# A change to a kernel

A Trainium2 kernel in Tile. Each change is traced through the code before it is run; then its result is given, and at the end why.

## The inputs

The reference program's inputs, by name, type and shape:

~~~text
x: float32 [6250, 256]
src: int32 [100000]
dst: int32 [100000]
edge_weight: float32 [100000]
L0_gnn_W0: float32 [256, 256]
L0_gnn_b0: float32 [256]
L0_gnn_g0: float32 [256]
L0_gnn_beta0: float32 [256]
L0_gnn_W1: float32 [256, 256]
L0_gnn_b1: float32 [256]
L0_gnn_g1: float32 [256]
L0_gnn_beta1: float32 [256]
L0_ffn_Wr: float32 [256, 8]
L0_ffn_br: float32 [8]
L0_ffn_ln_g: float32 [8, 256]
L0_ffn_ln_b: float32 [8, 256]
L0_ffn_W1: float32 [8, 256, 1024]
L0_ffn_b1: float32 [8, 1024]
L0_ffn_W2: float32 [8, 1024, 256]
L0_ffn_b2: float32 [8, 256]
L1_gnn_W_self: float32 [256, 256]
L1_gnn_b_self: float32 [256]
L1_gnn_W_msg: float32 [256, 256]
L1_gnn_b_msg: float32 [256]
L1_gnn_ln_gamma: float32 [256]
L1_gnn_ln_beta: float32 [256]
L1_ffn_attention_mask: float32 [8, 1, 1, 512]
L1_ffn_wr: float32 [256, 1]
L1_ffn_br: float32 [1]
L1_ffn_w1: float32 [256, 1024]
L1_ffn_b1: float32 [1024]
L1_ffn_w2: float32 [1024, 256]
L1_ffn_b2: float32 [256]
~~~

## The kernel

This version passes the check below. Parts that the changes do not touch are left out, as marked.

~~~python
from contextlib import ExitStack
import concourse.bass as bass
import concourse.tile as tile
from concourse import mybir
F32 = mybir.dt.float32
F16 = mybir.dt.float16
I32 = mybir.dt.int32
AF = mybir.ActivationFunctionType
OP = mybir.AluOpType
AX = mybir.AxisListType
PSUM = bass.MemoryType.PSUM
N = 6250
D = 256
E = 100000
P = 128
NB = 49
NPAD = NB * P
SB = 256
NI = 25
R = 18
NR = (E + R - 1) // R
JG = 7
NJG = NB // JG
IC = NI * R
SX = 16.0
SW = 64.0
EPS = 1e-5
FAR = 16384
NE = 8
HID = 1024
TB = 256
REG = NPAD + TB
NBLK = 56
ROW = 2 * D + 8
NPERM = NE * REG + TB
WC1 = 2 * 2 * HID + 16
WCOL = WC1 + 8 * 2 * D + D
C2 = (E + P - 1) // P
KK = N // 2 - 1
SMB = 11
LEAD = 7
# ... lines 42 to 47 stand in the diff
def bc_rows(ap, n):
    return bass.AP(tensor=ap.tensor, offset=ap.offset, ap=[[0, n], [1, ap.shape[1]]])
class K:
    def __init__(self, ctx, tc, A):
        self.ctx, self.tc, self.nc, self.A = ctx, tc, tc.nc, A
    def pool(self, name, bufs=1, psum=False):
        if psum:
            return self.tc.tile_pool(name=name, bufs=bufs, space=PSUM)
        return self.tc.tile_pool(name=name, bufs=bufs)
    def consts(self):
        nc = self.nc
        cp = self.cp = self.ctx.enter_context(self.pool("cp"))
        wk = self.ctx.enter_context(self.pool("cwk"))
        def iota(name, shape, pattern, base, cm, dt):
            f = cp.tile(shape, F32, name=name + "f")
            nc.gpsimd.iota(f, pattern=pattern, base=base, channel_multiplier=cm,
                           allow_small_or_imprecise_dtypes=True)
            if dt == F32:
                return f
            h = cp.tile(shape, F16, name=name)
            nc.vector.tensor_copy(h, f)
            return h
        self.pidx = iota("pidx", [P, 1], [[0, 1]], 0, 1, F32)
        jp = iota("jp", [P, P], [[1, P]], 0, -1, F32)
        self.jblk = iota("jblk", [P, NB], [[1, NB]], 0, 0, F32)
        self.iotaB = iota("iotaB", [P, NBLK], [[1, NBLK]], 0, 0, F32)
        self.iotaS = iota("iotaS", [P, SB], [[1, SB]], 0, 0, F16)
        self.identf = cp.tile([P, P], F32, name="identf")
        nc.vector.tensor_scalar(self.identf, jp, 0.0, None, op0=OP.is_equal)
        self.ident = cp.tile([P, P], F16, name="ident")
        nc.vector.tensor_scalar(self.ident, jp, 0.0, None, op0=OP.is_equal)
        self.stri = cp.tile([P, P], F16, name="stri")
        nc.vector.tensor_scalar(self.stri, jp, 0.0, None, op0=OP.is_gt)
        self.ltf = cp.tile([P, P], F32, name="ltf")
        nc.vector.tensor_scalar(self.ltf, jp, 0.0, None, op0=OP.is_lt)
        self.ones = cp.tile([P, P], F16, name="ones")
        nc.vector.memset(self.ones, 1.0)
        self.mhalf = cp.tile([P, 16], F32, name="mhalf")
        nc.vector.memset(self.mhalf, -0.5)
    def rsqrt(self, out, var, n, eps, scale=1.0):
        nc = self.nc
        t = self.wk.tile([P, n], F32, name=f"rs{n}")
        s2 = 1.0 / (scale * scale)
        nc.vector.tensor_scalar(t, var, s2, eps * s2, op0=OP.mult, op1=OP.add)
        nc.gpsimd.tensor_tensor(out, t, self.mhalf[:, :n], op=OP.pow)
    def norm0(self):
        nc, tc = self.nc, self.tc
        self.X0F = tc.dram_tile([NPAD, D], F32, name="X0F")
        self.wk = self.wk0
        G = JG
        for g in range(NB // G):
            xb = self.wk.tile([P, G, D], F32, name="xb", bufs=2)
            nc.sync.dma_start(xb, self.A["x"][g * G * P:(g + 1) * G * P, :].rearrange("(c p) f -> p c f", p=P))
            st = self.wk.tile([P, G, 6], F32, name="st0")
            mv = self.wk.tile([P, G, 2], F32, name="mv0")
            for c in range(G):
                nc.vector.bn_stats(st[:, c, :], xb[:, c, :])
                nc.vector.bn_aggr(mv[:, c, :], st[:, c, :])
            rs = self.wk.tile([P, G], F32, name="rs0")
            self.rsqrt(rs, mv[:, :, 1], G, EPS, SX)
            nm = self.wk.tile([P, G], F32, name="nm0")
            nc.vector.scalar_tensor_tensor(nm, mv[:, :, 0], -1.0, rs, op0=OP.mult, op1=OP.mult)
            xf = self.wk.tile([P, G, D], F32, name="xf", bufs=2)
            for c in range(G):
                nc.scalar.activation(xf[:, c, :], xb[:, c, :], AF.Identity, bias=nm[:, c:c + 1], scale=rs[:, c:c + 1])
            hs = self.x0hl[:, g * G:(g + 1) * G, :]
            nc.vector.tensor_copy(hs[:, :, 0:D], xf)
            nc.vector.tensor_sub(hs[:, :, D:2 * D], xf, hs[:, :, 0:D])
            nc.sync.dma_start(self.X0F[g * G * P:(g + 1) * G * P, :].rearrange("(c p) f -> p c f", p=P), xf)
        nc.vector.memset(self.x0hl[:, :, 2 * D:2 * D + 1], 1.0)
    def windows(self, pool, ps):
        nc, A = self.nc, self.A
        NH = A["heads"].shape[1]
        hi = pool.tile([P, NH], I32, name="hi")
        nc.sync.dma_start(hi, A["heads"])
        hf = pool.tile([P, NH], F32, name="hf")
        nc.vector.tensor_copy(hf, hi)
        edge = pool.tile([P, NB], F32, name="edge")
        nc.vector.tensor_scalar(edge, self.jblk, float(P), None, op0=OP.mult)
        cm = pool.tile([P, NB, NH], F32, name="cm")
        nc.vector.tensor_tensor(cm, bc(hf[:, None, :], [P, NB, NH]), bc(edge[:, :, None], [P, NB, NH]), op=OP.is_lt)
# ... lines 129 to 142 left out
    def bucket_consts(self, pool):
        nc = self.nc
        def iota(name, shape, pattern, base):
            f = pool.tile(shape, F32, name=name + "f", tag="iof")
            nc.gpsimd.iota(f, pattern=pattern, base=base, channel_multiplier=0, allow_small_or_imprecise_dtypes=True)
# ... lines 148 to 152 left out
    def buckets(self, pool, ps, g):
        nc = self.nc
        js = slice(g * JG, (g + 1) * JG)
# ... lines 156 to 160 left out
        sl = pool.tile([P, JG, R], F16, name="sl")
        nc.vector.scalar_tensor_tensor(sl, ti, -256.0, src, op0=OP.mult, op1=OP.add)
# ... lines 163 to 166 left out
        nc.vector.tensor_tensor(v, tj, bc(self.jblk[:, js, None], [P, JG, R]), op=OP.is_equal)
# ... lines 168 to 170 left out
        full = [P, JG, NI, R]
        nc.vector.tensor_tensor(B, bc(sb[:, :, None, :], full), bc(self.iotaI[:, None], full), op=OP.is_equal)
        BS = pool.tile([P, JG, 2 * NI, R], F16, name="BS")
        nc.vector.tensor_tensor(BS[:, :, 0:NI], B, bc(sl[:, :, None, :], full), op=OP.mult)
        nc.vector.tensor_tensor(BS[:, :, NI:2 * NI], B, bc(dl[:, :, None, :], full), op=OP.mult)
        po = ps.tile([P, JG, 2 * NI], F32, name="po")
        for t in range(JG):
# ... lines 178 to 188 left out
            nc.vector.tensor_tensor(oh, bc(rk[:, None, :], [P, P, R]), self.iotaL, op=OP.is_equal)
# ... lines 190 to 205 left out
    def split(self, out_hi, out_lo, src, scale, tmp):
        nc = self.nc
        nc.vector.tensor_scalar(out_hi, src, scale, None, op0=OP.mult)
        nc.vector.scalar_tensor_tensor(out_lo, src, scale, out_hi, op0=OP.mult, op1=OP.subtract)
# ... lines 210 to 240 left out
    def mp_pools(self, ctx, b=False):
# ... lines 242 to 244 left out
        self.px = ctx.enter_context(self.pool("px", 1, True))
        self.wa = ctx.enter_context(self.pool("wa", 3))
        self.wp = ctx.enter_context(self.pool("wp", 2))
    def p4_pools(self, ctx):
        self.pa = ctx.enter_context(self.pool("pa", 2, True))
        self.p4 = ctx.enter_context(self.pool("p4", 1, True))
        self.px = ctx.enter_context(self.pool("px4", 1, True))
        self.pf = ctx.enter_context(self.pool("pf", 2, True))
        self.py = ctx.enter_context(self.pool("py", 1, True))
        self.wr = ctx.enter_context(self.pool("wr", 1))
        self.w4 = ctx.enter_context(self.pool("w4", 1))
    def build(self, i, g):
        nc = self.nc
        js = slice(g * JG, (g + 1) * JG)
        d = self.wa.tile([P, P, JG], F16, name="dm")
        nc.vector.tensor_tensor(d, bc(self.slD[:, i, None, js], [P, P, JG]), self.iotaD, op=OP.is_equal)
        at = self.wa.tile([P, JG, SB], F16, name="at")
        for t in range(JG):
            if t % 2 == 0:
                p = self.pt.tile([P, 2, SB], F32, name="pa")
            s = self.wa.tile([P, SB], F16, name="sm", bufs=SMB)
            nc.vector.tensor_scalar(s, self.iotaS, self.slS[:, i, g * JG + t:g * JG + t + 1], None, op0=OP.is_equal)
            nc.tensor.matmul(p[:, t % 2, :], d[:, :, t], s, start=True, stop=True)
            if t % 2 or t == JG - 1:
                nc.scalar.copy(at[:, t - t % 2:t + 1, :], p[:, 0:t % 2 + 1, :])
            if t == JG - 1:
                nc.sync.dma_start(self.AT[i, :, js, :], at)
            yield at
    def apply(self, i, j, at, xhl, extra, acc):
        nc = self.nc
        for h in range(2):
            w = at[:, j % JG, h * P:(h + 1) * P]
# ... lines 277 to 287 left out
    def tr(self, uh):
        nc = self.nc
        pT = self.px.tile([P, 2, 2, P], F16, name="pT")
# ... lines 291 to 298 left out
    def linear(self, uT, W, brow):
        nc = self.nc
        ph = self.px.tile([P, D], F32, name="ph")
        nc.tensor.matmul(ph, self.ones, brow, start=True, stop=False)
        for k in range(2):
            for a, b in ((0, 0), (0, 1), (1, 0)):
                nc.tensor.matmul(ph, uT[:, a, k, :], W[:, k, b, :], start=False, stop=(k == 1 and a == 1))
        return ph
    def stats(self, ph, eps):
# ... lines 308 to 310 left out
        nc.vector.bn_stats(st, ph)
# ... lines 312 to 315 left out
    def spread(self, todo, n, gen, slots):
        for k in slots:
            todo.setdefault(n + k, []).append(gen)
    def run_todo(self, todo, n=None):
        for m in (sorted(todo) if n is None else [n]):
            for f in todo.pop(m, []):
                next(f, None)
    SLOTS_A = (-12, 9, 11, 13, 15, 17, 26, 28, 30, 32, 35)
    SLOTS_B = (-12, 1, 2, 6, 7, 11, 13, 14, 16, 17, 20, 21, 23, 24, 27, 30, 31, 33, 36, 38, 40, 43, 45)
    def layer_a(self):
        ats = {}
        def builds():
            for i in range(NI):
                for g in range(NJG):
                    for at in self.build(i, g):
                        ats[i, g] = at
                        yield
        b = builds()
        for _ in range(LEAD):
            next(b, None)
        prep = self.prep_experts()
        todo = {}
        for n in range(NI * NB):
            i, j = divmod(n, NB)
            if j == 0:
                acc = [self.pu.tile([P, D + 2], F32, name=f"acc{h}") for h in range(2)]
                for h in range(2):
                    if 2 * i + h < NB:
                        self.spread(todo, n + NB + 15 * h, self.post_a(2 * i + h, acc[h]), self.SLOTS_A)
            next(b, None)
            self.apply(i, j, ats[i, j // JG], self.x0hl, 1, acc)
            self.run_todo(todo, n)
            if n > 2 * NB and n % 8 == 0:
                next(prep, None)
        self.run_todo(todo)
        for _ in prep:
            pass
    def layer_b(self):
        nc = self.nc
        ats = {}
        def load(m):
            if m < NI * NJG:
                i, g = divmod(m, NJG)
                at = self.wa.tile([P, JG, SB], F16, name="at2", bufs=5)
                nc.sync.dma_start(at, self.AT[i, :, g * JG:(g + 1) * JG, :])
                ats[i, g] = at
        for m in range(4):
            load(m)
        todo = {}
        for n in range(NI * NB):
            i, j = divmod(n, NB)
            if j == 0:
                acc = [self.pu.tile([P, D + 2], F32, name=f"acc{h}") for h in range(2)]
                for h in range(2):
                    if 2 * i + h < NB:
                        self.spread(todo, n + NB + 24 * h, self.post_b(2 * i + h, acc[h]), self.SLOTS_B)
# ... lines 372 to 374 left out
            self.run_todo(todo, n)
        self.run_todo(todo)
    def post_a(self, blk, acc):
# ... lines 378 to 394 left out
        ph = self.linear(uT, self.W0, self.b0)
        yield
        t, mv = self.stats(ph, EPS * (SX * SW) ** 2)
        yield
        rs = wp.tile([P, 1], F32, name="rs")
        nc.gpsimd.tensor_tensor(rs, t, self.mhalf[:, :1], op=OP.pow)
        yield
        hn = wp.tile([P, D], F32, name="hn")
        nc.vector.tensor_scalar(hn, ph, mv[:, 0:1], rs, op0=OP.subtract, op1=OP.mult)
        yield
        nc.gpsimd.tensor_mul(hn, hn, self.g0)
        nc.gpsimd.tensor_add(hn, hn, self.be0)
        yield
        hh = wp.tile([P, D], F32, name="h")
        nc.scalar.activation(hh, hn, AF.Silu)
        nc.scalar.activation(self.x1hl[:, blk, 0:D], hh, AF.Copy, scale=SX)
        hs = wp.tile([P, D], F32, name="hs")
        nc.scalar.activation(hs, hh, AF.Copy, scale=SX)
        nc.gpsimd.tensor_sub(self.x1hl[:, blk, D:2 * D], hs, self.x1hl[:, blk, 0:D])
        nc.sync.dma_start(self.H1F[blk * P:(blk + 1) * P, :], hs)
    def post_b(self, blk, acc):
        nc, wp = self.nc, self.wp
        rows = slice(blk * P, (blk + 1) * P)
# ... lines 418 to 431 left out
        ph = self.linear(uT, self.W1, self.b1)
        yield
        t, mv = self.stats(ph, EPS * (SX * SW) ** 2)
        yield
        rs = wp.tile([P, 1], F32, name="rs")
        nc.gpsimd.tensor_tensor(rs, t, self.mhalf[:, :1], op=OP.pow)
        yield
        hn = wp.tile([P, D], F32, name="hn")
        nc.vector.tensor_scalar(hn, ph, mv[:, 0:1], rs, op0=OP.subtract, op1=OP.mult)
        yield
        nc.gpsimd.tensor_mul(hn, hn, self.g1)
        nc.gpsimd.tensor_add(hn, hn, self.be1)
        yield
        hh = wp.tile([P, D], F32, name="h")
        nc.scalar.activation(hh, hn, AF.Silu)
# ... lines 447 to 453 left out
        rs = wp.tile([P, 1], F32, name="rs")
        nc.gpsimd.tensor_tensor(rs, t, self.mhalf[:, :1], op=OP.pow)
        yield
        nm = wp.tile([P, 1], F32, name="nm")
        nc.vector.scalar_tensor_tensor(nm, mv[:, 0:1], -1.0, rs, op0=OP.mult, op1=OP.mult)
        xt = wp.tile([P, D], F32, name="xt")
        nc.scalar.activation(xt, x1, AF.Identity, bias=nm, scale=rs)
        yield
        t, mv = self.stats(xt, EPS)
        rs = wp.tile([P, 1], F32, name="rs")
        nc.gpsimd.tensor_tensor(rs, t, self.mhalf[:, :1], op=OP.pow)
        yield
        pX = self.px.tile([P, 2, P], F32, name="pX")
# ... lines 467 to 472 left out
        nc.vector.tensor_scalar(rs2, rs, SX, None, op0=OP.mult)
# ... lines 474 to 478 left out
        pr = self.px.tile([P, 24], F32, name="pr")
# ... lines 480 to 482 left out
        rf = wp.tile([P, ROW // 2], F32, name="row", bufs=3)
# ... lines 484 to 495 left out
        nc.vector.tensor_tensor(oh, bc(e2[:, :, None], [P, 2, 8]), bc(self.jblk[:, None, 0:8], [P, 2, 8]), op=OP.is_equal)
# ... lines 497 to 509 left out
        nc.vector.tensor_tensor(oh, oh, bc(t8[:, None, :], [P, 2, 8]), op=OP.mult)
        pf = wp.tile([P, 2], F32, name="pf")
        nc.vector.tensor_reduce(pf, oh, op=OP.add, axis=AX.X)
        pi = wp.tile([P, 2], I32, name="pi", bufs=3)
# ... lines 514 to 519 left out
        for k in range(2):
# ... lines 521 to 523 left out
            self.scat.append(st)
        yield
    def expert_bias(self, pool, ps):
        nc, A = self.nc, self.A
        lb = pool.tile([P, NE, 2], F32, name="elb", bufs=1)
        nc.sync.dma_start(lb, A["elb"])
        b1 = pool.tile([P, NE, 8], F32, name="eb1", bufs=1)
        nc.sync.dma_start(b1, A["eb1"])
        bo = pool.tile([P, NE, 8], F32, name="ebo", bufs=1)
# ... lines 533 to 535 left out
        for e in range(NE):
            f = pool.tile([P, 2, HID], F32, name="ebw", bufs=2)
            nc.sync.dma_start(f, A["ew1"][e].rearrange("(k p) h -> p k h", p=P))
            pb = ps.tile([P, 8], F32, name="pb", bufs=1)
# ... lines 540 to 546 left out
    def prep_experts(self):
# ... lines 548 to 553 left out
        for e in range(NE):
            for k in range(2):
# ... lines 556 to 560 left out
                nc.vector.scalar_tensor_tensor(h[:, 1], f, gs[:, e, k:k + 1], h[:, 0], op0=OP.mult, op1=OP.subtract)
# ... lines 562 to 572 left out
    def block_map(self, pool, ps):
# ... lines 574 to 592 left out
        full = [P, NBLK, 8]
        ge = pool.tile(full, F32, name="ge")
        nc.vector.tensor_tensor(ge, bc(self.iotaB[:, :, None], full), bc(cu[:, None, :], full), op=OP.is_ge)
        eb = pool.tile([P, NBLK], F32, name="eb")
        nc.vector.tensor_reduce(eb, ge, op=OP.add, axis=AX.X)
        nc.vector.tensor_tensor(ge, ge, bc(nb[:, None, :], full), op=OP.mult)
# ... lines 599 to 616 left out
    def experts(self):
        nc, tc = self.nc, self.tc
        W, XR, XT, HH, IDX, WT = {}, {}, {}, {}, {}, {}
        def load(b):
# ... lines 621 to 624 left out
            XR[b] = self.wx.tile([P, 2, ROW // 2], F32, name="xrw", bufs=4)
            nc.sync.dma_start(XR[b], self.PERM[bass.ds(r, TB), :].rearrange("(m p) c -> p m c", p=P))
            for n, (o, m) in enumerate(((0, WC1), (WC1, WCOL))):
                w = self.wx.tile([P, (m - o) // 2], F32, name=f"wt{n}", bufs=3)
                W[b, n] = w.bitcast(F16)
                nc.sync.dma_start(w, self.WPK[bass.ds(e, 1), :, o // 2:m // 2].rearrange("e p c -> p (e c)"))
        def turn(b):
# ... lines 632 to 641 left out
            XT[b] = self.wx.tile([P, 2, 2, TB], F16, name="xT", bufs=2)
# ... lines 643 to 649 left out
            WT[b] = self.wx.tile([P, 2], F32, name="wtok", bufs=3)
# ... lines 651 to 655 left out
            IDX[b] = self.wx.tile([P, 2], I32, name="ti", bufs=3)
            nc.vector.tensor_scalar(IDX[b], z, -1.0, None, op0=OP.add)
        def hidden(b):
            w = W[b, 0]
            bias = w[:, 4 * HID:WC1].bitcast(F32)
            HH[b] = self.wx.tile([P, 2, 8, TB], F16, name="hh", bufs=2)
            for c in range(0, 8, 2):
                ph = self.ph.tile([P, 2, TB], F32, name="ph")
                hf = self.wx.tile([P, 2, TB], F32, name="hf", bufs=3)
                for d in range(2):
                    n = 0
                    for k in range(2):
                        for a, q in ((0, 0), (0, 1), (1, 0)):
                            o = (k * 2 + q) * HID + (c + d) * P
                            nc.tensor.matmul(ph[:, d, :], w[:, o:o + P], XT[b][:, a, k, :], start=(n == 0), stop=(n == 5))
                            n += 1
                for d in range(2):
                    nc.scalar.activation(hf[:, d, :], ph[:, d, :], AF.Gelu, bias=bias[:, c + d:c + d + 1],
                                         scale=1.0 / (SX * SW))
                nc.vector.tensor_copy(HH[b][:, 0, c:c + 2, :], hf)
                nc.vector.tensor_sub(HH[b][:, 1, c:c + 2, :], hf, HH[b][:, 0, c:c + 2, :])
        def out(b):
            w, hh = W[b, 1], HH[b]
            for m in range(2):
                py = self.py.tile([P, D], F32, name="py")
# ... lines 681 to 686 left out
                y = self.wx.tile([P, D], F32, name="yo", bufs=4)
# ... lines 688 to 695 left out
        for b in range(NBLK + 1):
            if b < NBLK:
# ... lines 698 to 700 left out
                next(prep, None)
            if b:
                out(b - 1)
        for _ in prep:
            pass
    def prep4(self):
# ... lines 707 to 720 left out
        self.gam, self.bet = self.vec(b4, "gam"), self.vec(b4, "bet")
        self.wrv, self.brv = self.vec(b4, "wrv"), self.vec(b4, "brv")
# ... lines 723 to 725 left out
        self.b_sm = self.row2(b4, tw, ["bself", "bmsg"], SX * SW)
# ... lines 727 to 732 left out
        nc.vector.tensor_scalar(self.Wm, f, SW / SU, None, op0=OP.mult)
        self.Ws = b4.tile([P, 2, 2, D], F16, name="Ws")
        self.F1 = b4.tile([P, 2, 2, HID], F16, name="F1")
        self.F2 = b4.tile([P, 8, 2, D], F16, name="F2")
        for src, dst, k, c in [("wst", self.Ws, 2, 2)] + [("fw1", self.F1, 2, 1)] + [("fw2", self.F2, 8, 4)]:
            w = A[src].rearrange("(k p) n -> p k n", p=P)
            for o in range(0, k, c):
                f = tw.tile([P, c, w.shape[2]], F32, name=f"f{src}")
                nc.sync.dma_start(f, w[:, o:o + c, :])
                yield
                self.split(dst[:, o:o + c, 0], dst[:, o:o + c, 1], f, SW, None)
                yield
        f = tw.tile([P, P, OT], F32, name="iof")
        nc.gpsimd.iota(f, pattern=[[1, P], [0, OT]], base=0, channel_multiplier=0, allow_small_or_imprecise_dtypes=True)
        self.iotaO = b4.tile([P, P, OT], F16, name="iotaO")
        nc.vector.tensor_copy(self.iotaO, f)
        self.ws = b4.tile([P, NB], F32, name="ws")
        self.mask = b4.tile([P, NB], F32, name="mask")
    def norm2(self):
        nc = self.nc
        self.wk = self.w2
        for g in range(NB // JG):
            rows = slice(g * JG * P, (g + 1) * JG * P)
            xb = self.w2.tile([P, JG, D], F32, name="xb2", bufs=3)
            nc.sync.dma_start(xb, self.X1F[rows, :].rearrange("(c p) f -> p c f", p=P))
            st = self.w2.tile([P, JG, 6], F32, name="st2")
            mv = self.w2.tile([P, JG, 2], F32, name="mv2")
            for c in range(JG):
                nc.vector.bn_stats(st[:, c, :], xb[:, c, :])
                nc.vector.bn_aggr(mv[:, c, :], st[:, c, :])
            rs = self.w2.tile([P, JG], F32, name="rs2")
            self.rsqrt(rs, mv[:, :, 1], JG, EPS, SX)
            nm = self.w2.tile([P, JG], F32, name="nm2")
            nc.vector.scalar_tensor_tensor(nm, mv[:, :, 0], -1.0, rs, op0=OP.mult, op1=OP.mult)
            xf = self.w2.tile([P, JG, D], F32, name="xf2", bufs=2)
            for c in range(JG):
                nc.scalar.activation(xf[:, c, :], xb[:, c, :], AF.Identity, bias=nm[:, c:c + 1], scale=rs[:, c:c + 1])
            nc.scalar.dma_start(self.XN2[rows, :].rearrange("(c p) f -> p c f", p=P), xf)
    @staticmethod
    def chunk_range(j):
        import math
        per = E * P / N
        def slack(m):
            t = min(max(m * P / N, 0.0), 1.0)
            return 4.2 * math.sqrt(E * t * (1 - t)) + 32
        lo = max(0, math.floor((per * j - slack(j)) / P))
        hi = min(C2, math.ceil((per * (j + 1) + slack(j + 1)) / P))
        return lo, hi
    def flag2(self, pool, ps):
        nc = self.nc
        rng = [self.chunk_range(j) for j in range(NB)]
        lo = pool.tile([P, C2], F32, name="clo")
        hi = pool.tile([P, C2], F32, name="chi")
        runs = []
        for c in range(C2):
            js = [j for j in range(NB) if rng[j][0] <= c < rng[j][1]]
            v = (js[0] * P, (js[-1] + 1) * P)
            assert js == list(range(js[0], js[-1] + 1))
            if runs and runs[-1][2] == v:
                runs[-1][1] = c + 1
            else:
                runs.append([c, c + 1, v])
        for a, b, v in runs:
            nc.gpsimd.memset(lo[:, a:b], float(v[0]))
            nc.gpsimd.memset(hi[:, a:b], float(v[1]))
        pad = pool.tile([P, C2], F32, name="cpad")
        nc.vector.tensor_scalar(pad, self.dstf, float(FAR), None, op0=OP.is_equal)
        nc.vector.tensor_tensor(lo, self.dstf, lo, op=OP.is_ge)
        nc.vector.tensor_tensor(hi, self.dstf, hi, op=OP.is_lt)
        nc.vector.tensor_mul(lo, lo, hi)
        nc.vector.tensor_add(lo, lo, pad)
        c = pool.tile([P, 1], F32, name="fc2")
        nc.vector.tensor_reduce(c, lo, op=OP.add, axis=AX.X)
        ch = pool.tile([P, 1], F16, name="fh2")
        nc.vector.tensor_copy(ch, c)
        pf = ps.tile([P, 1], F32, name="pc")
        nc.tensor.matmul(pf, self.ones, ch, start=True, stop=True)
        self.fl2 = self.cp.tile([P, 1], I32, name="fl2")
        nc.vector.tensor_scalar(self.fl2, pf, float(C2 * P), None, op0=OP.is_equal)
    def rsq(self, out, v, n):
# ... lines 813 to 833 stand in the diff
                if q == 0:
                    gen = self.group(G)
                    next(gen)
                u = self.w4.tile([P, D], F32, name="u4", bufs=2)
                nc.sync.dma_start(u, agg[j * P:(j + 1) * P, 0:D])
                nc.vector.tensor_scalar(u, u, SU, None, op0=OP.mult)
                for _ in self.post2(G, q, u):
                    pass
                if q == G["n"] - 1:
                    for _ in gen:
                        pass
            return
        rng = [self.chunk_range(j) for j in range(NB)]
        raw, ring, todo = {}, {}, {}
        nxt = [0, 0]
        def gathers(upto):
            while nxt[0] < min(upto, C2):
                c = nxt[0]
                raw[c] = self.wr.tile([P, D], F32, name="raw", bufs=RAW)
                nc.gpsimd.indirect_dma_start(out=raw[c], out_offset=None, in_=self.XN2,
                                             in_offset=bass.IndirectOffsetOnAxis(ap=self.srci[:, c:c + 1], axis=0))
                nxt[0] += 1
        def weighted(upto):
            while nxt[1] < min(upto, C2):
                c = nxt[1]
                gathers(c + RAW)
                t, w, f = self.wr.tile([P, 2, D], F16, name="rows", bufs=RING), self.w8[:, c:c + 1], raw.pop(c)
                nc.scalar.activation(t[:, 0, :], f, AF.Copy, scale=w)
                nc.vector.scalar_tensor_tensor(t[:, 1, :], f, w, t[:, 0, :], op0=OP.mult, op1=OP.subtract)
                ring[c] = t
                nxt[1] += 1
        hot = {}
        def onehots():
            for j in range(NB):
                lo, hi = rng[j]
                dr = self.w4.tile([P, 32], F16, name="dr", bufs=3)
# ... lines 870 to 884 stand in the diff
                gen = self.group(G)
                next(gen)
            lo, hi = rng[j]
# ... lines 888 to 921 stand in the diff
        u = agg
        if len(agg.shape) == 3:
            t = w4.tile([P, D], F32, name="t4")
# ... lines 925 to 931 stand in the diff
        for k in range(2):
            for a in range(2):
# ... lines 934 to 945 stand in the diff
            for a, b in ((0, 0), (0, 1), (1, 0)):
# ... lines 947 to 956 stand in the diff
        G["ph"] = self.p4.tile([P, 4, D], F32, name="ph4")
        G["st"] = w4.tile([P, 4, 6], F32, name="st4")
# ... lines 959 to 1026 stand in the diff
            pf = self.pf.tile([P, 4 * P], F32, name="pf4")
            m = 0
            for k in range(2):
                for a, b in ((0, 0), (0, 1), (1, 0)):
# ... lines 1031 to 1042 stand in the diff
            for c in range(8):
# ... lines 1044 to 1055 stand in the diff
        last = self.ws[:, NB - 1:NB]
        v = pool.tile([P, 1], F32, name="sv")
        nc.vector.tensor_scalar(v, self.pidx, float(N - (NB - 1) * P), None, op0=OP.is_lt)
        nb = pool.tile([P, 1], F32, name="snb")
        nc.vector.tensor_scalar(nb, v, -big, big, op0=OP.mult, op1=OP.add)
        nc.vector.tensor_mul(last, last, v)
        nc.vector.tensor_add(last, last, nb)
        key = pool.tile([P, 1], I32, name="skey")
        nc.vector.memset(key, 0)
        i16 = pool.tile([P, 15], I32, name="si16")
        nc.gpsimd.iota(i16, pattern=[[1, 15]], base=1, channel_multiplier=0)
        full = [P, 15, NB]
        def to_float(bits, key, n):
            s = pool.tile([P, n], I32, name=f"sb{n}")
            nc.vector.tensor_scalar(s, key, 31, -1, op0=OP.arith_shift_right, op1=OP.bitwise_xor)
            nc.vector.tensor_scalar(s, s, -2 ** 31, None, op0=OP.bitwise_or)
            nc.vector.tensor_tensor(bits, s, key, op=OP.bitwise_xor)
        for r in range(8):
            sh = 28 - 4 * r
            cand = pool.tile([P, 15], I32, name="scand")
            nc.vector.tensor_scalar(cand, i16, sh, None, op0=OP.logical_shift_left)
            nc.vector.tensor_tensor(cand, cand, bc(key, [P, 15]), op=OP.bitwise_or)
            th = pool.tile([P, 15], I32, name="sth")
            to_float(th, cand, 15)
            cm = pool.tile(full, F16, name="scm")
            nc.vector.tensor_tensor(cm, bc(self.ws[:, None, :], full), bc(th.bitcast(F32)[:, :, None], full), op=OP.is_ge)
            ct = pool.tile([P, 15], F16, name="sct")
            with nc.allow_low_precision(reason="counts up to 49 are exact"):
                nc.vector.tensor_reduce(ct, cm, op=OP.add, axis=AX.X)
            pc = ps.tile([P, 64], F32, name="pc")
            nc.tensor.matmul(pc[:, 0:15], self.ones, ct, start=True, stop=True)
            ok = pool.tile([P, 15], F32, name="sok")
            nc.vector.tensor_scalar(ok, pc[:, 0:15], float(KK), None, op0=OP.is_ge)
            m = pool.tile([P, 1], F32, name="sm")
            nc.vector.tensor_reduce(m, ok, op=OP.add, axis=AX.X)
            mi = pool.tile([P, 1], I32, name="smi")
            nc.vector.tensor_copy(mi, m)
            nc.vector.tensor_scalar(mi, mi, sh, None, op0=OP.logical_shift_left)
            nc.vector.tensor_tensor(key, key, mi, op=OP.bitwise_or)
        tb = pool.tile([P, 1], I32, name="stb")
        to_float(tb, key, 1)
        t = tb.bitcast(F32)
        gt = pool.tile([P, NB], F32, name="sgt")
        nc.vector.tensor_scalar(gt, self.ws, t, None, op0=OP.is_gt)
        eq = pool.tile([P, NB], F16, name="seq")
        nc.vector.tensor_scalar(eq, self.ws, t, None, op0=OP.is_equal)
        c1 = pool.tile([P, 1], F32, name="sc1")
        nc.vector.tensor_reduce(c1, gt, op=OP.add, axis=AX.X)
        c2 = pool.tile([P, 1], F16, name="sc2")
        nc.vector.tensor_copy(c2, c1)
        pc = ps.tile([P, 64], F32, name="pc")
        nc.tensor.matmul(pc[:, 63:64], self.ones, c2, start=True, stop=True)
        need = pool.tile([P, 1], F32, name="sneed")
        nc.vector.tensor_scalar(need, pc[:, 63:64], -1.0, float(KK), op0=OP.mult, op1=OP.add)
        pe = ps.tile([P, 64], F32, name="pc")
        nc.tensor.matmul(pe[:, 0:NB], self.ones, eq, start=True, stop=True)
        one = pool.tile([P, NB], F32, name="sone")
        nc.vector.memset(one, 1.0)
        inc = pool.tile([P, NB], F32, name="sinc")
        nc.vector.tensor_tensor_scan(inc, one, pe[:, 0:NB], 0.0, OP.mult, OP.add)
        nc.vector.tensor_tensor(inc, inc, pe[:, 0:NB], op=OP.subtract)
        pr = ps.tile([P, 64], F32, name="pc")
        nc.tensor.matmul(pr[:, 0:NB], self.stri, eq, start=True, stop=True)
        nc.vector.tensor_tensor(inc, inc, pr[:, 0:NB], op=OP.add)
        ok = pool.tile([P, NB], F32, name="sok2")
        nc.vector.tensor_scalar(ok, inc, need, None, op0=OP.is_lt)
        nc.vector.tensor_mul(ok, ok, eq)
        nc.vector.tensor_add(self.mask, gt, ok)
    def finish(self, pool, out):
        nc = self.nc
        for b in range(NB):
            o = pool.tile([P, D], F32, name="of", bufs=6)
            nc.vector.scalar_tensor_tensor(o, self.yw[:, b, :], self.mask[:, b:b + 1], self.base[:, b, :],
                                           op0=OP.mult, op1=OP.add)
            n = min(P, N - b * P)
            (nc.sync if b % 2 else nc.scalar).dma_start(out[b * P:b * P + n, :], o[0:n, :])
    def slow_agg(self, row, col, table, weighted):
        nc, tc = self.nc, self.tc
        with self.pool("sl", 1) as q, self.pool("slp", 1, True) as ps:
            z = q.tile([P, 10, 260], F32, name="z")
# ... lines 1136 to 1176 left out
    def slow_posts(self, post):
        for b in range(NB):
            acc = self.wp.tile([P, D + 1], F32, name="sacc")
            self.nc.sync.dma_start(acc, self.AGG[b * P:(b + 1) * P, 0:D + 1])
            for _ in post(b, acc):
                pass
def body(tc, A):
    with ExitStack() as ctx:
# ... lines 1185 to 1199 left out
        with ExitStack() as c1:
# ... lines 1201 to 1212 left out
            with k.pool("tw") as tw:
                k.W0 = k.lin_weights(big, tw, "w0t", SW)
                k.W1 = k.lin_weights(big, tw, "w1t", SW)
                k.b0 = k.row2(big, tw, ["b0"], SX * SW)
                k.b1 = k.row2(big, tw, ["b1"], SX * SW)
                k.g0, k.be0, k.g1, k.be1 = (k.vec(big, n) for n in ("g0", "be0", "g1", "be1"))
                f = tw.tile([P, P, JG], F32, name="idf")
                nc.gpsimd.iota(f, pattern=[[1, P], [0, JG]], base=1, channel_multiplier=0,
# ... lines 1221 to 1243 left out
            with k.pool("bx1") as bx1:
# ... lines 1245 to 1253 left out
                with cmp.Else(), ExitStack() as c2:
# ... lines 1255 to 1258 left out
                    for _ in k.prep_experts():
# ... lines 1260 to 1273 left out
        with ExitStack() as c1:
            b4 = k.b4 = c1.enter_context(k.pool("b4"))
            with ExitStack() as c2:
# ... lines 1277 to 1279 left out
                nc.gpsimd.iota(k.trash2, pattern=[[P, 2]], base=NPAD + 1, channel_multiplier=1,
                               allow_small_or_imprecise_dtypes=True)
                k.pt = c2.enter_context(k.pool("ptx", 1, True))
                k.ph = c2.enter_context(k.pool("phx", 4, True))
# ... lines 1284 to 1289 left out
            k.base = b4.tile([P, NB, D], F32, name="base")
# ... lines 1291 to 1307 left out
def layout(inputs):
# ... lines 1309 to 1315 left out
    dw = np.concatenate([dst, np.full(pad, FAR, dst.dtype)]).reshape(NR, R)
    win = np.concatenate([sw, dw], 1)
    tail = np.concatenate([np.zeros((P, R), src.dtype), np.full((P, R), FAR, dst.dtype)], 1)
    a["win"] = np.concatenate([win, tail], 0)
    nh = -(-NR // P)
    a["heads"] = np.concatenate([dw[:, 0], np.full(nh * P - NR, FAR, dst.dtype)]).reshape(P, nh)
# ... lines 1322 to 1324 left out
    for n in ("b0", "g0", "b1", "g1"):
# ... lines 1326 to 1333 left out
    fl = lambda t, v, n: np.concatenate([t, np.full(n - E, v, t.dtype)])
# ... lines 1335 to 1341 left out
    a["gam"], a["bet"] = g("L1_gnn_ln_gamma")[None], g("L1_gnn_ln_beta")[None]
    a["wrv"], a["brv"] = np.ascontiguousarray(g("L1_ffn_wr").T), g("L1_ffn_br")[None]
# ... lines 1344 to 1347 left out
def kernel(**inputs):
    import numpy as _np
    import concourse.bacc as _bacc
    from concourse.bass_utils import run_bass_kernel_spmd as _run
# ... lines 1352 to 1362 left out
~~~

## The check

Each version is built for the chip and then run in the instruction-level simulator with its race detector on. The run must end, and the outputs must be finite and agree with the reference within bounds. A version can fail by a data race, a semaphore race, a deadlock, NaN or inf, wrong values, a read of memory that it has not written, or a refusal by the build. The simulator fills memory that was never written with NaN and refuses most reads of bytes that still belong to an earlier tile. Tile gives a tile its slot at its first write; tiles of one tag take their slots in the order in which the code first writes them, while other ready work may be reordered; a deadlock over slots is found when the kernel is built.

## Change 1, to the kernel above

~~~diff
--- before.py
+++ after.py
@@ -42,6 +42,7 @@
 OT = 8
 RING = 44
 RAW = 10
+HOTS = 2
 SU = 8.0
 def bc(ap, shape):
     return ap.to_broadcast(shape)
@@ -813,21 +814,38 @@
         nc = self.nc
         i = self.w4.tile([P, n], I32, name=f"rqi{n}")
         nc.vector.tensor_scalar(i, v.bitcast(I32), 1, None, op0=OP.arith_shift_right)
+        yield 1
         nc.vector.tensor_scalar(i, i, -1.0, float(0x5F3759DF), op0=OP.mult, op1=OP.add)
+        nc.vector.tensor_scalar(v, v, -0.5, None, op0=OP.mult)
+        yield 1
         y = i.bitcast(F32)
         s = self.w4.tile([P, n], F32, name=f"rqs{n}")
         for _ in range(4):
             nc.vector.tensor_mul(s, y, y)
+            yield 1
             nc.vector.tensor_mul(s, s, v)
-            nc.vector.tensor_scalar(s, s, -0.5, 1.5, op0=OP.mult, op1=OP.add)
-            nc.vector.tensor_mul(out, y, s)
+            yield 1
+            nc.vector.scalar_tensor_tensor(out, s, 1.5, y, op0=OP.add, op1=OP.mult)
+            yield 1
             y = out
+    def acquire(self, name):
+        while name in self.locks:
+            yield 1
+        self.locks.add(name)
+    def at(self, todo, n, gen):
+        todo.setdefault(n, []).append(gen)
+    def tick(self, todo, n):
+        for gen in todo.pop(n, []):
+            d = next(gen, None)
+            if d:
+                self.at(todo, n + d, gen)
     GS = [4] * 12 + [1]
     def part4(self, agg=None):
         nc = self.nc
+        self.locks = set()
         blocks = []
         for g, n in enumerate(self.GS):
-            G = {"g": g, "n": n, "b0": sum(self.GS[:g])}
+            G = {"g": g, "n": n, "done": 0, "b0": sum(self.GS[:g])}
             blocks += [(G, q) for q in range(n)]
         if agg is not None:
             for j, (G, q) in enumerate(blocks):
@@ -870,15 +888,15 @@
                 nc.vector.tensor_scalar(dr[:, 0:hi - lo], self.dstf[:, lo:hi], float(-P * j), None, op0=OP.add)
                 for c0 in range(lo, hi, OT):
                     T = min(OT, hi - c0)
-                    d = self.w4.tile([P, P, OT], F16, name="d4", bufs=3)
+                    d = self.w4.tile([P, P, OT], F16, name="d4", bufs=HOTS + 2)
                     nc.vector.tensor_tensor(d[:, :, 0:T], bc(dr[:, None, c0 - lo:c0 - lo + T], [P, P, T]),
                                             self.iotaO[:, :, 0:T], op=OP.is_equal)
                     hot[j, c0] = d
                     yield
         hots = onehots()
-        next(hots)
+        for _ in range(HOTS):
+            next(hots)
         n = 0
-        busy = 0
         weighted(rng[0][1])
         for j, (G, q) in enumerate(blocks):
             if q == 0:
@@ -888,34 +906,26 @@
             nhi = rng[j + 1][1] if j + 1 < NB else C2
             pa = self.pa.tile([P, 2, D], F32, name="pa4")
             end = n + hi - lo
-            self.spread(todo, end, self.post2(G, q, pa), self.SLOTS_P)
+            self.at(todo, end - 6, self.post2(G, q, pa))
             if q == G["n"] - 1:
-                t = end + self.SLOTS_P[-1] + 1
-                sl = [t + k for k in self.SLOTS_G]
-                t = max(sl[-1] + 3, busy)
-                z = (G["n"] + 1) // 2
-                sl += [t + 2 * k for k in range(2 * z)]
-                t = sl[-1] + 2
-                sl += [t + 4 * k for k in range(8 + 2 * G["n"])]
-                busy = sl[-1] + 1
-                self.spread(todo, 0, gen, sl)
+                self.at(todo, end + 12, gen)
             for c in range(lo, hi):
                 if (c - lo) % OT == 0:
                     next(hots, None)
                     d = hot.pop((j, c))
                 weighted(hi + -(-(nhi - hi) * (c - lo + 1) // (hi - lo)))
                 nc.tensor.matmul(pa, d[:, :, (c - lo) % OT], ring[c], start=(c == lo), stop=(c == hi - 1))
-                self.run_todo(todo, n)
+                self.tick(todo, n)
                 n += 1
-        self.run_todo(todo)
-    SLOTS_P = (-6, 2, 4, 7, 12, 17)
-    SLOTS_G = (-8, 0, 1, 3, 6, 9, 14, 18, 20, 22)
+        while todo:
+            self.tick(todo, n)
+            n += 1
     def post2(self, G, q, agg):
         nc, w4 = self.nc, self.w4
         j = G["b0"] + q
         x = w4.tile([P, D], F32, name="xn4", bufs=2)
         nc.sync.dma_start(x, self.XN2[j * P:(j + 1) * P, :])
-        yield
+        yield 8
         xh = w4.tile([P, 2, D], F16, name="xh4")
         nc.scalar.copy(xh[:, 0, :], x)
         nc.vector.tensor_sub(xh[:, 1, :], x, xh[:, 0, :])
@@ -925,7 +935,8 @@
             nc.scalar.copy(t, agg[:, 0, :])
             u = w4.tile([P, D], F32, name="u4", bufs=2)
             nc.vector.tensor_tensor(u, t, agg[:, 1, :], op=OP.add)
-        yield
+        yield 2
+        yield from self.acquire("px")
         pT = self.px.tile([P, 2 * D], F32, name="pT")
         px = pT[:, 0:D].bitcast(F16).rearrange("p (a k c) -> p a k c", a=2, k=2)
         pu = pT[:, D:2 * D].rearrange("p (k c) -> p k c", k=2)
@@ -934,12 +945,15 @@
                 nc.tensor.transpose(px[:, a, k, :], xh[:, a, k * P:(k + 1) * P], self.ident)
         for k in range(2):
             nc.tensor.transpose(pu[:, k, :], u[:, k * P:(k + 1) * P], self.identf)
-        yield
+        yield 3
         xT = w4.tile([P, 2, 2, P], F16, name="xT4")
         nc.scalar.copy(xT, px)
         uT = w4.tile([P, 2, P], F32, name="uT4")
         nc.scalar.copy(uT, pu)
-        yield
+        self.locks.remove("px")
+        yield 5
+        if q == 0:
+            yield from self.acquire("ph")
         ph = G["ph"][:, q, :]
         nc.tensor.matmul(ph, self.ones, self.b_sm, start=True, stop=False, skip_group_check=True)
         for k in range(2):
@@ -947,10 +961,11 @@
                 nc.tensor.matmul(ph, xT[:, a, k, :], self.Ws[:, k, b, :], start=False, stop=False, skip_group_check=True)
         for k in range(2):
             nc.tensor.matmul(ph, uT[:, k, :], self.Wm[:, k, :], start=False, stop=(k == 1), skip_group_check=True)
-        yield
+        yield 5
         nc.vector.bn_stats(G["st"][:, q, :], ph)
+        yield 1
         nc.vector.bn_aggr(G["mv"][:, q, :], G["st"][:, q, :])
-        yield
+        G["done"] += 1
     def group(self, G):
         nc, w4 = self.nc, self.w4
         n, b0 = G["n"], G["b0"]
@@ -959,68 +974,90 @@
         G["mv"] = w4.tile([P, 4, 2], F32, name="mv4")
         yield
         full = [P, n, D]
+        half = [slice(q, min(q + 2, n)) for q in range(0, n, 2)]
         sc = SX * SW
+        while G["done"] < n:
+            yield 1
+        yield from self.acquire("chain")
         x2 = w4.tile([P, 4, D], F32, name="x2g")
         x3 = x2[:, 0:n, :]
         nc.sync.dma_start(x3, self.X1F[b0 * P:(b0 + n) * P, :].rearrange("(c p) f -> p c f", p=P))
-        yield
         v = w4.tile([P, 4], F32, name="v4")
         nc.vector.tensor_scalar(v[:, 0:n], G["mv"][:, 0:n, 1], EPS * sc * sc, None, op0=OP.add)
+        yield 1
         rs = w4.tile([P, 4], F32, name="r4")
-        self.rsq(rs[:, 0:n], v[:, 0:n], n)
-        yield
+        yield from self.rsq(rs[:, 0:n], v[:, 0:n], n)
         hn = w4.tile([P, 4, D], F32, name="hn4")
         for q in range(n):
             nc.vector.tensor_scalar(hn[:, q, :], G["ph"][:, q, :], G["mv"][:, q, 0:1], rs[:, q:q + 1],
                                     op0=OP.subtract, op1=OP.mult)
+            yield 1
+        self.locks.remove("ph")
         h = hn[:, 0:n, :]
-        yield
-        nc.vector.tensor_tensor(h, h, bc(self.gam[:, None, :], full), op=OP.mult)
-        nc.vector.tensor_tensor(h, h, bc(self.bet[:, None, :], full), op=OP.add)
-        yield
+        for w, op in ((self.gam, OP.mult), (self.bet, OP.add)):
+            for i in half:
+                nc.vector.tensor_tensor(hn[:, i], hn[:, i], bc(w[:, None, :], [P, i.stop - i.start, D]), op=op)
+                yield 1
+        yield 2
         nc.scalar.activation(h, h, AF.Gelu)
-        yield
-        nc.vector.tensor_tensor(x3, x3, h, op=OP.add)
+        yield 4
         st = w4.tile([P, 4, 6], F32, name="st5")
         mv = w4.tile([P, 4, 2], F32, name="mv5")
+        for i in half:
+            nc.vector.tensor_tensor(x2[:, i], x2[:, i], hn[:, i], op=OP.add)
+            yield 1
         for q in range(n):
             nc.vector.bn_stats(st[:, q, :], x3[:, q, :])
+            yield 1
+        for q in range(n):
             nc.vector.bn_aggr(mv[:, q, :], st[:, q, :])
-        yield
+        yield 1
         s2 = 1.0 / (SX * SX)
         nc.vector.tensor_scalar(v[:, 0:n], mv[:, 0:n, 1], s2, EPS * s2, op0=OP.mult, op1=OP.add)
+        yield 1
         rs = w4.tile([P, 4], F32, name="r5")
-        self.rsq(rs[:, 0:n], v[:, 0:n], n)
+        yield from self.rsq(rs[:, 0:n], v[:, 0:n], n)
         nm = w4.tile([P, 4], F32, name="nm5")
         nc.vector.scalar_tensor_tensor(nm[:, 0:n], mv[:, 0:n, 0], -1.0, rs[:, 0:n], op0=OP.mult, op1=OP.mult)
-        yield
+        yield 1
         z = w4.tile([P, 4, D], F32, name="z4")
         zz = z[:, 0:n, :]
+        zh = w4.tile([P, 4, 2, D], F16, name="zh4")
         for q in range(n):
             nc.scalar.activation(z[:, q, :], x3[:, q, :], AF.Identity, bias=nm[:, q:q + 1], scale=rs[:, q:q + 1])
-        zh = w4.tile([P, 4, 2, D], F16, name="zh4")
+            if q % 2:
+                yield 1
+        yield 1
         nc.scalar.copy(zh[:, 0:n, 0, :], zz)
-        yield
-        nc.vector.tensor_tensor(zh[:, 0:n, 1, :], zz, zh[:, 0:n, 0, :], op=OP.subtract)
-        yield
-        nc.vector.scalar_tensor_tensor(self.base[:, b0:b0 + n, :], zz, 1.0 / SX, x3, op0=OP.mult, op1=OP.add)
-        sc1 = w4.tile([P, D], F32, name="scr4")
-        for q in range(n):
-            nc.vector.scalar_tensor_tensor(sc1, z[:, q, :], 1.0 / SX, self.wrv, op0=OP.mult, op1=OP.mult,
-                                           accum_out=self.ws[:, b0 + q:b0 + q + 1])
-        nc.vector.tensor_scalar(self.ws[:, b0:b0 + n], self.ws[:, b0:b0 + n], self.brv[:, 0:1], None, op0=OP.add)
-        yield
+        yield 3
+        for i in half:
+            nc.vector.tensor_tensor(zh[:, i, 1, :], z[:, i], zh[:, i, 0, :], op=OP.subtract)
+            yield 1
         zT = w4.tile([P, 2, 2, 4 * P], F16, name="zT4")
+        yield from self.acquire("ffn")
         for q in range(0, n, 2):
             m = min(2, n - q)
+            yield from self.acquire("px")
             pT = self.px.tile([P, 2 * D], F32, name="pT").bitcast(F16).rearrange("p (a k c) -> p a k c", a=2, k=2)
             for e in range(m):
                 for a in range(2):
                     for k in range(2):
                         nc.tensor.transpose(pT[:, a, k, e * P:(e + 1) * P], zh[:, q + e, a, k * P:(k + 1) * P], self.ident)
-            yield
+            yield 2
             nc.scalar.copy(zT[:, :, :, q * P:(q + m) * P], pT[:, :, :, 0:m * P])
-            yield
+            self.locks.remove("px")
+            yield 1
+        for i in half:
+            nc.vector.scalar_tensor_tensor(self.base[:, b0 + i.start:b0 + i.stop, :], z[:, i], 1.0 / SX, x2[:, i],
+                                           op0=OP.mult, op1=OP.add)
+            yield 1
+        sc1 = w4.tile([P, D], F32, name="scr4")
+        for q in range(n):
+            nc.vector.scalar_tensor_tensor(sc1, z[:, q, :], 1.0 / SX, self.wrv, op0=OP.mult, op1=OP.mult,
+                                           accum_out=self.ws[:, b0 + q:b0 + q + 1])
+            yield 1
+        nc.vector.tensor_scalar(self.ws[:, b0:b0 + n], self.ws[:, b0:b0 + n], self.brv[:, 0:1], None, op0=OP.add)
+        self.locks.remove("chain")
         N4 = n * P
         hh = w4.tile([P, 2, 8, 4 * P], F16, name="hh4")
         for c in range(8):
@@ -1031,12 +1068,15 @@
                     nc.tensor.matmul(pf[:, 0:N4], self.F1[:, k, b, c * P:(c + 1) * P], zT[:, a, k, 0:N4],
                                      start=(m == 0), stop=(m == 5))
                     m += 1
+                    if m == 3:
+                        yield 2
             hf = w4.tile([P, 4 * P], F32, name="hf4", bufs=2)
             act = dict(bias=self.fb1[:, c:c + 1], scale=1.0 / sc)
             nc.scalar.activation(hf[:, 0:N4], pf[:, 0:N4], AF.Gelu_apprx_tanh, **act)
             nc.scalar.activation(hh[:, 0, c, 0:N4], pf[:, 0:N4], AF.Gelu_apprx_tanh, **act)
             nc.vector.tensor_sub(hh[:, 1, c, 0:N4], hf[:, 0:N4], hh[:, 0, c, 0:N4])
-            yield
+            yield 1
+        yield 2
         for q in range(n):
             py = self.py.tile([P, D], F32, name="py4")
             nc.tensor.matmul(py, self.ones, self.fb2, start=True, stop=False)
@@ -1044,12 +1084,12 @@
                 for a, b in ((0, 0), (0, 1), (1, 0)):
                     nc.tensor.matmul(py, hh[:, a, c, q * P:(q + 1) * P], self.F2[:, c, b, :], start=False,
                                      stop=(c == 7 and a == 1))
-                if c == 3:
-                    yield
+                if c % 2:
+                    yield 2
             y = w4.tile([P, D], F32, name="yw4", bufs=2)
             nc.vector.tensor_scalar(y, py, self.ws[:, b0 + q:b0 + q + 1], 1.0 / SW, op0=OP.mult, op1=OP.mult)
             nc.sync.dma_start(self.YW[(b0 + q) * P:(b0 + q + 1) * P, :], y)
-            yield
+        self.locks.remove("ffn")
     def select(self, pool, ps):
         nc = self.nc
         big = -3.0e38
~~~

### Trace

1. The diff, hunk by hunk.
 - Constants: new `HOTS = 2`.
 - `rsq`: becomes a generator, scales `v` by -0.5 in place, fuses the last two operations. Tags `rqi{n}`, `rqs{n}`.
 - New `acquire`, `at`, `tick`, `self.locks`, `G["done"]`; these act only while the kernel is traced.
 - `d4`: 3 slots become 4, and two one-hots are made ahead.
 - `part4`: slot tables go; `post2` starts at `end - 6`, `group` at `end + 12`.
 - `post2`: locks "px" and "ph" around PSUM tags `pT` and `ph4`; numeric yields.
 - `group`: locks "chain" and "ffn"; work cut into halves; `base`/`ws` moved after the transposes; `pf4` and `py4` chains split by yields.

2. `rsq` arithmetic. `i` is formed from `v.bitcast(I32)` before `v` is overwritten by `v * -0.5`. Then s = y*y*(-0.5v), and `scalar_tensor_tensor(out, s, 1.5, y, op0=OP.add, op1=OP.mult)` gives (1.5 - 0.5vy²)y, the former Newton step. From trip 2 on, `y` is `out`, read and written at equal addresses. One fp32 immediate and two SBUF tensors suit VectorE. Does anybody need the unscaled `v` later? The second use starts with `tensor_scalar(v[:, 0:n], mv[:, 0:n, 1], ...)`, a full rewrite. Both calls are `yield from self.rsq`, so the body does run. `norm0` and `norm2` call `rsqrt`, a different function.

3. `tick`. `d = next(gen, None)`; a bare yield would return None and drop the generator silently. The only bare yield in `group` is the first, consumed by `next(gen)` at `q == 0`. `post2` yields 8, 2, 3, 5, 5, 1; `acquire` and `rsq` yield 1; every other yield of `group` carries 1 to 4. No generator is lost. The pop comes first and d ≥ 1, so nothing is added to the list being walked.

4. Does `while todo` end? Keys are entered at `end - 6`, with `end = n + hi - lo`. Block 0: lo 0, slack(1) = 4.2·44.8+32 = 220, hi = ceil(2268/128) = 18. Block 48: lo = floor((98304-203)/128) = 766, hi = 782, so 16 chunks. Every key lies ahead of the current `n`, and the last gen sits at `end + 12`. No key is stranded below `n`.

5. Lock cycles. "px" is held over one yield and then removed by its own holder. "ph" is taken by `post2` q = 0 and removed by `group` after "chain" is taken. The "chain" holder wants "ffn" and "px", never "ph". The "ffn" holder wants only "px". The order ph, chain, ffn, px is acyclic. `done < n` is waited for before "chain", so a group holding "chain" has all its ph blocks. `remove("ph")` cannot raise, since done == n implies q = 0 acquired it.

6. Only q = 0 acquires "ph". Can q = 1 of the next group write the new `ph4` while the old one is still in use? `post2` reaches the ph matmuls at end-6+8+2+3+5 = end+12, and done at end+18. The group sees done at about end+18 or 19, has one yield, 14 in `rsq`, and four for `hn`: "ph" is free near end+38. Block 4 runs chunks 60 to 84, 24 chunks, so q = 0 of group 1 asks at end+36 and spins about two ticks. q = 1 asks 24 or more later. A middle block has about 27 chunks, so q = 0 asks near end+39. Group 12 has n = 1 and no q = 1. No overtaking, provided "chain" is free.

7. Chain occupancy: 1+14+4+4+2+4+2+4+1+1+14+1+3+3+2, then 6 for transposes, 2 for base, 4 for ws: roughly 70 ticks. A group period is about 84 at the start (18+21+22+23), 108 in the middle, 86 for group 11. So "chain" is free for groups 1 to 11. The ffn stage lasts about 12+24+2+32 = 70, starting at 58; the next request is at least 84+58 = 142, after 128. Group 12 comes only 16 chunks after group 11 and does wait on "chain"; no later block reuses `xT4` or `uT4`. The spin simply ends.

8. Tile lifetimes. Tags `x2g`, `v4`, `r4`, `hn4`, `st5`, `mv5`, `r5`, `nm5`, `z4`, `zh4`, `scr4`: the last reads (transposes of `zh`, `base`, `ws`) are traced before `remove("chain")`. `zT4` is created before "ffn" is acquired, but its first write is the scalar copy inside the lock. `hh4`, `hf4`, `yw4` lie within "ffn". `st4` and `mv4` of the next group are first written after "ph" is held, and the old `mv` is last read by `hn`, before the release. No new tile's write is traced before an old one's reader, so no slot wait needs later work.

9. `post2` reads `agg` at end+2; the stop matmul is traced at tick end-1. `pa4` has 2 slots; block j+2 writes its tile at least 16 ticks after block j ended. `xh4` is read at end+4 and rewritten over 15 ticks later. A two-tick stall on "px" does not reach that. `xT4` is read by end+14, next written near end+31.

10. One-hots. Two are made ahead; at each OT group `next(hots, None)` adds one before the pop. Live: current plus two ahead = 3, and the slots are `HOTS + 2` = 4. `dr` has 3 slots; each block has at least two d4 tiles (16 chunks) and usually three or four, so at most blocks j and j+1 are being drawn from. Every index `(c - lo) % OT` read is below T, which was written.

11. PSUM. `pa` 2 banks, `ph4` 2, `pT` 1, `pf4` 2, `py4` 1: 8, unchanged. q = 0 and q = 1 share a bank of `ph4`, and the Trainium skill (PSUM page) says a start clears the whole bank's bits in the written quadrants. Each q's matmuls stand in one uninterrupted step, so q = 0 is complete before q = 1 starts. The split `pf4` and `py4` chains now have foreign matmuls between them; do those clear their bits? They go to other tiles, and two tiles do not share a bank. Closed by the bank count.

12. Shapes. `half` is (0,2),(2,4) for n = 4 and (0,1) for n = 1; all slices and `bc(..., [P, i.stop - i.start, D])` match. Together they cover 0..n. `base` still uses x2 after h was added, and `ws` gets its bias before `y` reads it.

13. Slow path. `for _ in self.post2(...)` ignores the delays; locks are taken free each time; `gen` is drained after the last q, when done equals n. No spin.

14. Space. d4 grows by 128·8·2 = 2048 B. Visible sums: `w4` about 60,400 B, `wr` 55,296 B, `b4` about 76,800 B, `cp` and three [P, 782] arrays about 13,700 B, small tiles about 1,200 B: near 207,500 of about 212,800 B. Left-out lines hold more constants, so the total cannot be completed. This stays a residual doubt.

15. Weighing. No fault follows from the printed lines. The riskiest access is the next group's write to the single `ph4` slot guarded only at q = 0; step 6 closes it through `if q == 0: yield from self.acquire("ph")` and the block length. The remaining doubts are the 2 KiB of SBUF and unseen lines. The forecast is that the version passes.

Verdict before the run: it passes the check (chance of passing: 87 in 100).

### Result

The version passed the check.

## Why change 1 passed

A near version deadlocked:

~~~text
DeadlockException: Deadlock detected!
Tile x2g_58477 (needed by I-58478, InstDMACopy from kernel.py::980) is waiting for a slot of tag 'x2g' (without tag= or offset=, a tile's tag is its name) of pool 'w4' (bufs=1); all of that tag's slots are held by x2g_58386.
Tile py4_58484 (needed by I-58485, InstMatmult from kernel.py::1077) is waiting for a slot of tag 'py4' (without tag= or offset=, a tile's tag is its name) of pool 'py' (bufs=1); all of that tag's slots are held by py4_58442.
[cut]
~~~

From that version to this one:

~~~diff
--- before.py
+++ after.py
@@ -846,5 +846,5 @@
         blocks = []
         for g, n in enumerate(self.GS):
-            G = {"g": g, "n": n, "b0": sum(self.GS[:g])}
+            G = {"g": g, "n": n, "done": 0, "b0": sum(self.GS[:g])}
             blocks += [(G, q) for q in range(n)]
         if agg is not None:
@@ -909,5 +909,5 @@
             self.at(todo, end - 6, self.post2(G, q, pa))
             if q == G["n"] - 1:
-                self.at(todo, end + 18, gen)
+                self.at(todo, end + 12, gen)
             for c in range(lo, hi):
                 if (c - lo) % OT == 0:
@@ -966,4 +966,5 @@
         yield 1
         nc.vector.bn_aggr(G["mv"][:, q, :], G["st"][:, q, :])
+        G["done"] += 1
     def group(self, G):
         nc, w4 = self.nc, self.w4
@@ -976,4 +977,7 @@
         half = [slice(q, min(q + 2, n)) for q in range(0, n, 2)]
         sc = SX * SW
+        while G["done"] < n:
+            yield 1
+        yield from self.acquire("chain")
         x2 = w4.tile([P, 4, D], F32, name="x2g")
         x3 = x2[:, 0:n, :]
@@ -1054,4 +1058,5 @@
             yield 1
         nc.vector.tensor_scalar(self.ws[:, b0:b0 + n], self.ws[:, b0:b0 + n], self.brv[:, 0:1], None, op0=OP.add)
+        self.locks.remove("chain")
         N4 = n * P
         hh = w4.tile([P, 2, 8, 4 * P], F16, name="hh4")
~~~

The tightest place is the one-slot `x2g` tile, with the other single-slot tiles around it, between the last two groups. `GS` ends in a group of one block, and that block has only 16 chunks. The near version started that group at `end + 18` with no lock. By count that is 16 ticks after the group before it, whose `base` line still had to read the old `x2g`.

The message fits. `x2g_58477` waits for a slot held by `x2g_58386`, only 91 ids apart. `py4_58484` waits behind `py4_58442`: about 106 ticks after its own start (blocks 44 to 47 have 24+23+22+21 = 90 chunks, then 16), the group two before is in its `py4` stage. That these are the last three groups is likely; the message names no group, and the printed part does not show the whole cycle.

The rule is given by the check: a tile takes its slot at its first write, and tiles of one tag are first written in code order. Here `yield from self.acquire("chain")` stands before the `x2g` DMA, and `self.locks.remove("chain")` follows the last read by `base` and `ws`. So each new tile's write is traced after the old tile's readers. `while G["done"] < n` also keeps `mv4` from being read before its last `bn_aggr` is traced.

On a chip. No chip run of this version is shown, and a pass in the simulator leaves that open.

The trace in hindsight. The forecast was right, and steps 7 and 8 decided it: they saw that the one-block group waits on "chain" and that all readers precede the release.

Step 7 is false in "A group period is about 84 at the start (18+21+22+23)". Those are group 0's own blocks; the gap to group 1's request is blocks 4 to 7, 24+24+24+25 = 97. Its "starting at 58" recounts to 60, since its own terms sum to 60. Its "108 in the middle, 86 for group 11" is also off: `chunk_range` gives middle blocks 28 chunks, so 112, and blocks 44 to 47 sum to 90. In step 9, "rewritten over 15 ticks later" fails for the last block, where its own tick count gives 14. None of these changes the result.

Step 15 ranked the `ph4` write as riskiest. That is closed by step 6, but the near run points at "chain".

Step 14 rested on left-out lines; the pass settles that the extra 2048 B of `d4` fit.

To carry over. When software-pipelined generators share one-slot tiles and each engine issues in the written order (`tc.manual_schedule`), check the shortest group: its first write of each tile should be traced after the previous group's last read, by a lock or a counted gap.
